# A change to a kernel

A Trainium2 kernel in Tile for eight cores. Each change is traced through the code before it is run; then its result is given, and at the end why.

## The inputs

From the reference program:

~~~python
kernel_name = 'mk_decoder_preln_d1_seqx_r4_195fe3'
~~~

The reference program's inputs, by name, type and shape, before any split over the cores:

~~~text
x: bfloat16 [16, 128, 1024]
ctx_4096: bfloat16 [16, 128, 1024]
L0_attn_Wq: bfloat16 [1024, 1024]
L0_attn_Wk: bfloat16 [1024, 256]
L0_attn_Wv: bfloat16 [1024, 256]
L0_attn_Wo: bfloat16 [1024, 1024]
L0_ffn_W_res: bfloat16 [16, 1024]
L0_ffn_W_pre: bfloat16 [4, 1024]
L0_ffn_W_post: bfloat16 [4, 1024]
L0_ffn_H_res_base: bfloat16 [4, 4]
L0_ffn_H_pre_base: bfloat16 [4]
L0_ffn_H_post_base: bfloat16 [4]
L0_ffn_gate: bfloat16 [1]
L0_ffn_W_branch: bfloat16 [256, 256]
~~~

## The kernel

This version passes the check below.

~~~python
import numpy as np
import ml_dtypes
from concourse import mybir
F32 = mybir.dt.float32
BF = mybir.dt.bfloat16
ALU = mybir.AluOpType
AF = mybir.ActivationFunctionType
X = mybir.AxisListType.X
NEG = -1.0e9
CORES = [list(range(8))]
def input_shard_spec():
    s = (("core_a", "core_b", "hbm"), None, None)
    return {"x": s, "ctx_4096": s}
def _consts():
    n = 128
    t = np.arange(n)
    I = np.eye(n)
    def fwd(freqs, even):
        m = np.zeros((n, n))
        ang = 2 * np.pi * np.outer(t, freqs) / n
        m[:, :64] = np.cos(ang)
        m[:, 64:] = -np.sin(ang)
        if even:
            m[:, 64] = (-1.0) ** t
        return m
    fe = np.arange(64)
    fo = np.arange(64) + 0.5
    Fe, Fo = fwd(fe, True), fwd(fo, False)
    sw = np.concatenate([np.arange(64, 128), np.arange(64)])
    def inv(freqs, even, conj_first, scale):
        g1 = np.zeros((n, n))
        g2 = np.zeros((n, n))
        ang = 2 * np.pi * np.outer(freqs, t) / n
        c, s = np.cos(ang) * 2 / n, np.sin(ang) * 2 / n
        g1[:64], g1[64:] = c, c
        sgn = 1.0 if conj_first else -1.0
        g2[:64], g2[64:] = sgn * s, -sgn * s
        if even:
            g1[0] = 1.0 / n
            g1[64] = (-1.0) ** t / n
            g2[0] = 0
            g2[64] = 0
        return g1 * scale, g2 * scale
    G1, G2 = inv(fe, True, True, 1.0)
    Ge1, Ge2 = inv(fe, True, False, 0.5)
    Go1, Go2 = inv(fo, False, False, 0.5)
    D = I.copy()
    D[127, :] -= 1.0
    sel = np.zeros((n, n))
    sel[127, :] = 1.0
    R = np.zeros((n, n))
    for b in range(4):
        for d in range(16):
            R[b * 32 + d + 16, b * 32 + d] = -1.0
            R[b * 32 + d, b * 32 + d + 16] = 1.0
    invf = 1.0 / (500000.0 ** (np.arange(0, 32, 2) / 32.0))
    ang = np.outer(np.tile(invf, 8), t)
    cos, sin = np.cos(ang), np.sin(ang)
    mN = np.where(t[None, :] > t[:, None], NEG, 0.0)
    mT = mN.T
    first = dict(ident=I, R=R, cos=cos, sin=sin, D=D, Fe=Fe, Fesw=Fe[:, sw], Fo=Fo, Fosw=Fo[:, sw])
    second = dict(mN=mN, mT=mT, G1=G1, G2=G2, Ge1=Ge1, Ge2=Ge2, Go1=Go1, Go2=Go2, sel=sel)
    return first, second
def kernel(tc, ins, outs):
    nc = tc.nc
    V, S, T, G = nc.vector, nc.scalar, nc.tensor, nc.gpsimd
    out = outs[0]
    first, second = _consts()
    pools = []
    def bfarr(d):
        return np.concatenate([d[k] for k in d], axis=1).astype(ml_dtypes.bfloat16)
    import contextlib
    with contextlib.ExitStack() as es:
        cp = es.enter_context(tc.sbuf_pool(name="cp", bufs=1))
        wk = es.enter_context(tc.sbuf_pool(name="wk", bufs=2))
        big = es.enter_context(tc.sbuf_pool(name="big", bufs=1))
        wqp = es.enter_context(tc.sbuf_pool(name="wqp", bufs=2))
        psA = es.enter_context(tc.psum_pool(name="psA", bufs=2))
        psB = es.enter_context(tc.psum_pool(name="psB", bufs=4))
        def pb(dt=F32):
            w = 512 if dt == F32 else 1024
            return psB.tile([128, w], dt, name="pb")
        S.preload_act_table_set("natural_log_exp_and_others")
        x = cp.tile([128, 2, 1024], BF, name="x")
        for b in range(2):
            nc.sync.dma_start(x[:, b], ins["x"][b])
        cst1 = cp.tile([128, 128 * len(first)], BF, name="cst1")
        c1 = nc.inline_tensor(bfarr(first), name="cst_first")
        G.dma_start(cst1[:], c1[:, :])
        cst2 = cp.tile([128, 128 * len(second)], BF, name="cst2")
        c2 = nc.inline_tensor(bfarr(second), name="cst_second")
        C = {}
        for i, k in enumerate(first):
            C[k] = cst1[:, i * 128 : (i + 1) * 128]
        for i, k in enumerate(second):
            C[k] = cst2[:, i * 128 : (i + 1) * 128]
        ident = C["ident"]
        ctx = cp.tile([128, 2, 1024], BF, name="ctx")
        for b in range(2):
            G.dma_start(ctx[:, b], ins["ctx_4096"][b])
        G.dma_start(cst2[:], c2[:, :])
        wkk = cp.tile([128, 8, 256], BF, name="wkk")
        nc.sync.dma_start(wkk[:], ins["L0_attn_Wk"][:, :].rearrange("(a p) n -> p a n", p=128))
        wqv = ins["L0_attn_Wq"][:, :].rearrange("(a p) n -> p a n", p=128)
        wq2 = big.tile([128, 8, 2, 4, 128], BF, name="wq2", offset=16384)
        for a in range(4):
            wq = wqp.tile([128, 2, 1024], BF, name="wq")
            nc.sync.dma_start(wq[:], wqv[:, 2 * a : 2 * a + 2])
            for i in range(2):
                for h in range(2):
                    V.tensor_copy(wq2[:, 2 * a + i, h].rearrange("p j (r d) -> p j r d", r=4), wq[:, i, 512 * h : 512 * h + 512].rearrange("p (r j d) -> p j r d", r=4, j=4))
        wv = cp.tile([128, 8, 256], BF, name="wv")
        nc.sync.dma_start(wv[:], ins["L0_attn_Wv"][:, :].rearrange("(a p) n -> p a n", p=128))
        wo = big.tile([128, 8, 1024], BF, name="wo", offset=0)
        wov = ins["L0_attn_Wo"][:, :].rearrange("(h r j d) n -> r d h j n", h=2, r=4, j=4, d=32)
        for r in range(4):
            for h in range(2):
                nc.sync.dma_start(wo[32 * r : 32 * r + 32, 4 * h : 4 * h + 4], wov[r][:, h])
        wb = cp.tile([128, 2, 256], BF, name="wb")
        nc.sync.dma_start(wb[:], ins["L0_ffn_W_branch"][:, :].rearrange("(a p) n -> p a n", p=128))
        wc = cp.tile([24, 1024], BF, name="wc")
        nc.sync.dma_start(wc[0:16], ins["L0_ffn_W_res"][:, :])
        nc.sync.dma_start(wc[16:20], ins["L0_ffn_W_pre"][:, :])
        nc.sync.dma_start(wc[20:24], ins["L0_ffn_W_post"][:, :])
        base = cp.tile([128, 25], BF, name="base")
        nc.sync.dma_start(base[:, 0:16], ins["L0_ffn_H_res_base"][:, :].flatten().partition_broadcast(128))
        nc.sync.dma_start(base[:, 16:20], ins["L0_ffn_H_pre_base"][:].partition_broadcast(128))
        nc.sync.dma_start(base[:, 20:24], ins["L0_ffn_H_post_base"][:].partition_broadcast(128))
        nc.sync.dma_start(base[:, 24:25], ins["L0_ffn_gate"][:].partition_broadcast(128))
        kz = cp.tile([128, 2, 4, 256], BF, name="kz")
        G.memset(kz[:], 0.0)
        vz = cp.tile([128, 2, 2, 4, 160], BF, name="vz")
        G.memset(vz[:], 0.0)
        oz = cp.tile([128, 4, 160], BF, name="oz")
        G.memset(oz[:], 0.0)
        G.memset(oz[:, :, 0:32], 1.0)
        ozf = oz[:].rearrange("p r c -> p (r c)")
        eps = cp.tile([128, 2], F32, name="eps")
        G.memset(eps[:, 0:1], 1e-5)
        G.memset(eps[:, 1:2], 1.1920929e-07)
        def mm(o, l, r, start, stop, **kw):
            T.matmul(o, l, r, start=start, stop=stop, skip_group_check=True, **kw)
        def ln_stats(src, tag):
            st = wk.tile([128, 2, 6], F32, name="st")
            for h in range(2):
                V.bn_stats(st[:, h], src[:, 512 * h : 512 * h + 512])
            mv = wk.tile([128, 2], F32, name="mv")
            V.bn_aggr(mv[:], st[:])
            lv = wk.tile([128, 1], F32, name="lv")
            S.activation(lv[:], mv[:, 1:2], AF.Ln, bias=eps[:, 0:1])
            rs = wk.tile([128, 1], F32, name="rs" + tag)
            S.activation(rs[:], lv[:], AF.Exp, scale=-0.5)
            nmr = wk.tile([128, 1], F32, name="nmr" + tag)
            V.scalar_tensor_tensor(nmr[:], mv[:, 0:1], -1.0, rs[:], ALU.mult, ALU.mult)
            return mv, rs, nmr
        xT = cp.tile([128, 8, 2, 128], BF, name="xT")
        for b in range(2):
            mv, rs, nmr = ln_stats(x[:, b], "1")
            xh = wk.tile([128, 1024], BF, name="xh", tag="s1")
            V.tensor_scalar(xh[:], x[:, b], rs[:], nmr[:], ALU.mult, ALU.add)
            pt = pb(BF)
            for k in range(8):
                T.transpose(pt[:, 128 * k : 128 * k + 128], xh[:, 128 * k : 128 * k + 128], ident)
            S.copy(xT[:, :, b], pt[:].rearrange("p (k t) -> p k t", k=8))
        Vs = {}
        for nm in ("Fe", "Fesw", "Fo", "Fosw"):
            Vs[nm] = cp.tile([128, 2, 1024], BF, name="V" + nm)
        for b in range(2):
            vp = wk.tile([128, 1024], BF, name="vp", tag="s2")
            for h in range(2):
                sl = slice(512 * h, 512 * h + 512)
                p = pb()
                mm(p[:], C["D"], ctx[:, b, sl], True, True)
                V.tensor_copy(vp[:, sl], p[:])
            for i, nm in enumerate(Vs):
                for h in range(2):
                    sl = slice(512 * h, 512 * h + 512)
                    p = pb()
                    mm(p[:], C[nm], vp[:, sl], True, True)
                    if i % 2:
                        S.copy(Vs[nm][:, b, sl], p[:])
                    else:
                        V.tensor_copy(Vs[nm][:, b, sl], p[:])
        cosb = C["cos"].unsqueeze(1).to_broadcast([128, 4, 128])
        sinb = C["sin"].unsqueeze(1).to_broadcast([128, 4, 128])
        qT = cp.tile([128, 8, 256], BF, name="qT")
        def rope(pq, dst):
            qr = wk.tile([128, 512], BF, name="qr")
            S.copy(qr[:], pq[:])
            q3 = qr[:].rearrange("p (m t) -> p m t", t=128)
            qc = wk.tile([128, 512], BF, name="qc")
            qs = wk.tile([128, 512], BF, name="qs")
            V.tensor_tensor(qc[:].rearrange("p (m t) -> p m t", t=128), q3, cosb, op=ALU.mult)
            V.tensor_tensor(qs[:].rearrange("p (m t) -> p m t", t=128), q3, sinb, op=ALU.mult)
            pr = pb()
            mm(pr[:], ident, qc[:], True, False)
            mm(pr[:], C["R"], qs[:], False, True)
            dst(pr)
        pk = pb()
        for hf in range(2):
            for a in range(8):
                mm(pk[:, 256 * hf : 256 * hf + 256], wkk[:, a, 128 * hf : 128 * hf + 128], xT[:, a].rearrange("p b t -> p (b t)"), a == 0, a == 7)
        def dk(pr):
            for r in range(4):
                o = kz[32 * r : 32 * r + 32, :, r]
                i = pr[32 * r : 32 * r + 32].rearrange("p (h t) -> p h t", h=2)
                if r % 2:
                    S.copy(o, i)
                else:
                    V.tensor_copy(o, i)
        rope(pk, dk)
        for m2 in range(4):
            pq = pb()
            for mi in range(2):
                m = 2 * m2 + mi
                for a in range(8):
                    mm(pq[:, 256 * mi : 256 * mi + 256], wq2[:, a, m // 4, m % 4], xT[:, a].rearrange("p b t -> p (b t)"), a == 0, a == 7)
            def dq(pr, m2=m2):
                S.copy(qT[:, 2 * m2 : 2 * m2 + 2], pr[:].rearrange("p (m t) -> p m t", m=2))
            rope(pq, dq)
        for b in range(2):
            pv = pb()
            for a in range(8):
                mm(pv[:, 0:256], xT[:, a, b], wv[:, a], a == 0, a == 7)
            S.copy(vz[:, b, :, :, 0:32], pv[:, 0:256].rearrange("p (h r d) -> p h r d", h=2, r=4))
        wcT = cp.tile([128, 8, 24], BF, name="wcT")
        pw = pb(BF)
        for k in range(8):
            T.transpose(pw[:, 24 * k : 24 * k + 24], wc[0:24, 128 * k : 128 * k + 128], ident[0:24, 0:24])
        V.tensor_copy(wcT[:], pw[:, 0:192].rearrange("p (k n) -> p k n", k=8))
        g1 = cp.tile([128, 4], F32, name="g1")
        V.tensor_scalar(g1[:, 0:1], base[:, 24:25], -80.0, None, ALU.max)
        S.activation(g1[:, 1:2], g1[:, 0:1], AF.Exp, scale=-1.0)
        V.tensor_scalar(g1[:, 2:3], g1[:, 1:2], 1.0, None, ALU.add)
        V.reciprocal(g1[:, 3:4], g1[:, 2:3])
        gi = cp.tile([128, 16], F32, name="gi")
        G.memset(gi[:], 0.0)
        omg = cp.tile([128, 1], F32, name="omg")
        V.tensor_scalar(omg[:], g1[:, 3:4], -1.0, 1.0, ALU.mult, ALU.add)
        for i in range(4):
            V.tensor_copy(gi[:, 5 * i : 5 * i + 1], omg[:])
        SC = 1.0 / np.sqrt(32.0)
        x1s, Hs, outb = {}, {}, {}
        def attention(b):
            bs = slice(128 * b, 128 * b + 128)
            negm = wk.tile([128, 2, 4, 4], BF, name="negm")
            PT = wk.tile([128, 8, 512], BF, name="PT")
            ctxT = wk.tile([128, 8, 128], BF, name="ctxT")
            mN = C["mN"].unsqueeze(1).to_broadcast([128, 4, 128])
            mT = C["mT"].unsqueeze(1).to_broadcast([128, 4, 128])
            for hf in range(2):
                for j in range(4):
                    p = pb()
                    mm(p[:].rearrange("p (r k) -> p r k", r=4), ident, mN, True, False)
                    mm(p[:].rearrange("p (r k) -> p r k", r=4), qT[:, 4 * hf + j, bs], kz[:, hf, :, bs], False, True)
                    V.tensor_reduce(negm[:, hf, j], p[:].rearrange("p (r k) -> p r k", r=4), axis=X, op=ALU.max, negate=True)
            for hf in range(2):
                for r in range(4):
                    g = 4 * hf + r
                    p = pb()
                    p3 = p[:].rearrange("p (j q) -> p j q", j=4)
                    mm(p3, ident, mT, True, False)
                    mm(p3, kz[:, hf, r, bs], qT[:, 4 * hf : 4 * hf + 4, bs], False, False)
                    for j in range(4):
                        mm(p[:, 128 * j : 128 * j + 128], negm[:, hf, j, r : r + 1].to_broadcast([128, 128]), ident, False, j == 3)
                    S.activation(PT[:, g], p[:], AF.Exp, scale=SC)
                pc = pb()
                ps = pb()
                vzf = vz[:, b, hf].rearrange("p r c -> p (r c)")
                for r in range(4):
                    mm(pc[:], vzf[:, 128 * r : 128 * r + 128], PT[:, 4 * hf + r], r == 0, r == 3)
                    mm(ps[:], ozf[:, 128 * r : 128 * r + 128], PT[:, 4 * hf + r], r == 0, r == 3)
                lns = wk.tile([128, 512], F32, name="lns")
                S.activation(lns[:], ps[:], AF.Ln)
                rin = wk.tile([128, 512], F32, name="rin")
                S.activation(rin[:], lns[:], AF.Exp, scale=-1.0)
                V.tensor_tensor(ctxT[:, 4 * hf : 4 * hf + 4].rearrange("p j q -> p (j q)"), pc[:], rin[:], op=ALU.mult)
            px = psA.tile([128, 1024], F32, name="pa")
            for h in range(2):
                sl = slice(512 * h, 512 * h + 512)
                mm(px[:, sl], ident, x[:, b, sl], True, False)
                for m in range(8):
                    mm(px[:, sl], ctxT[:, m], wo[:, m, sl], False, m == 7)
            mv, rs, nmr = ln_stats(px, "2")
            x2h = wk.tile([128, 1024], BF, name="x2h", tag="s2")
            S.activation(x2h[:], px[:], AF.Identity, bias=nmr[:], scale=rs[:])
            x1 = wk.tile([128, 1024], BF, name="x1")
            V.tensor_copy(x1[:], px[:])
            x1s[b] = (x1, x2h)
        def xattn(b):
            x1, x2h = x1s[b]
            A = wk.tile([128, 1024], BF, name="A")
            Bp = wk.tile([128, 1024], BF, name="Bp")
            for h in range(2):
                sl = slice(512 * h, 512 * h + 512)
                p = pb()
                mm(p[:], C["Fe"], x2h[:, sl], True, True)
                qf = wk.tile([128, 512], BF, name="qf")
                S.copy(qf[:], p[:])
                V.tensor_tensor(A[:, sl], qf[:], Vs["Fe"][:, b, sl], op=ALU.mult)
                V.tensor_tensor(Bp[:, sl], qf[:], Vs["Fesw"][:, b, sl], op=ALU.mult)
            W = wk.tile([128, 1024], BF, name="W")
            for h in range(2):
                p = pb()
                for c in range(4):
                    ct = 4 * h + c
                    cs = slice(128 * ct, 128 * ct + 128)
                    mm(p[:, 128 * c : 128 * c + 128], A[:, cs], C["G1"], True, False)
                    mm(p[:, 128 * c : 128 * c + 128], Bp[:, cs], C["G2"], False, True)
                p3 = p[:].rearrange("p (c l) -> p c l", c=4)
                T9 = wk.tile([128, 4, 9], F32, name="T9")
                R = wk.tile([128, 4, 128], F32, name="R")
                for c in range(4):
                    V.max(T9[:, c, 0:8], p3[:, c])
                    V.match_replace(R[:, c], T9[:, c, 0:8], p3[:, c], -3.0e38)
                V.tensor_reduce(T9[:, :, 8], R[:], axis=X, op=ALU.max)
                d9 = wk.tile([128, 4, 9], F32, name="d9")
                V.tensor_tensor(d9[:], T9[:], T9[:, :, 0:1].to_broadcast([128, 4, 9]), op=ALU.subtract)
                e9 = wk.tile([128, 4, 9], F32, name="e9")
                S.activation(e9[:], d9[:], AF.Exp)
                s9 = wk.tile([128, 4], F32, name="s9")
                V.tensor_reduce(s9[:], e9[:], axis=X, op=ALU.add)
                l9 = wk.tile([128, 4], F32, name="l9")
                S.activation(l9[:], s9[:], AF.Ln)
                nb = wk.tile([128, 4], F32, name="nb")
                V.scalar_tensor_tensor(nb[:], T9[:, :, 0], -1.0, l9[:], ALU.mult, ALU.subtract)
                E = wk.tile([128, 4, 128], BF, name="E")
                for c in range(4):
                    S.activation(E[:, c], p3[:, c], AF.Exp, bias=nb[:, c : c + 1])
                    V.scalar_tensor_tensor(W[:, 512 * h + 128 * c : 512 * h + 128 * c + 128], p3[:, c], T9[:, c, 8:9], E[:, c], ALU.is_ge, ALU.mult)
            WT = wk.tile([128, 1024], BF, name="WT")
            pt = pb(BF)
            for k in range(8):
                T.transpose(pt[:, 128 * k : 128 * k + 128], W[:, 128 * k : 128 * k + 128], ident)
            S.copy(WT[:], pt[:])
            px = psA.tile([128, 1024], F32, name="pa")
            for h in range(2):
                sl = slice(512 * h, 512 * h + 512)
                mm(px[:, sl], ident, x1[:, sl], True, False)
                mm(px[:, sl], C["sel"], ctx[:, b, sl], False, False)
                for f in ("e", "o"):
                    p = pb()
                    mm(p[:], C["F" + f], WT[:, sl], True, True)
                    wf = wk.tile([128, 512], BF, name="wf")
                    S.copy(wf[:], p[:])
                    for i, sw in ((1, ""), (2, "sw")):
                        pr = wk.tile([128, 512], BF, name="pr%d" % i)
                        V.tensor_tensor(pr[:], wf[:], Vs["F" + f + sw][:, b, sl], op=ALU.mult)
                        mm(px[:, sl], C["G%s%d" % (f, i)], pr[:], False, f == "o" and i == 2)
            Hs[b] = px
        def ffn_a(b):
            px = Hs[b]
            mv, rs, nmr = ln_stats(px, "3")
            x3 = wk.tile([128, 1024], BF, name="x3")
            S.activation(x3[:], px[:], AF.Identity, bias=nmr[:], scale=rs[:])
            s3 = wk.tile([128, 4], F32, name="s3")
            V.scalar_tensor_tensor(s3[:, 0:1], mv[:, 1:2], rs[:], rs[:], ALU.mult, ALU.mult)
            S.activation(s3[:, 1:2], s3[:, 0:1], AF.Ln, bias=eps[:, 1:2])
            S.activation(s3[:, 2:3], s3[:, 1:2], AF.Exp, scale=-0.5)
            pt = pb(BF)
            for k in range(8):
                T.transpose(pt[:, 128 * k : 128 * k + 128], x3[:, 128 * k : 128 * k + 128], ident)
            x3T = wk.tile([128, 1024], BF, name="x3T", tag="s1")
            S.copy(x3T[:], pt[:])
            pl = pb()
            for k in range(8):
                mm(pl[:, 0:24], x3T[:, 128 * k : 128 * k + 128], wcT[:, k], k == 0, k == 7)
            L = wk.tile([128, 24], F32, name="L")
            V.scalar_tensor_tensor(L[:], pl[:, 0:24], s3[:, 2:3], base[:, 0:24], ALU.mult, ALU.add)
            L44 = L[:, 0:16].rearrange("p (i j) -> p i j", i=4)
            rm = wk.tile([128, 6], F32, name="rm")
            V.tensor_reduce(rm[:], L[:].rearrange("p (i j) -> p i j", i=6), axis=X, op=ALU.max)
            Z1 = wk.tile([128, 24], F32, name="Z1")
            V.tensor_tensor(Z1[:].rearrange("p (i j) -> p i j", i=6), L[:].rearrange("p (i j) -> p i j", i=6), rm[:].unsqueeze(2).to_broadcast([128, 6, 4]), op=ALU.subtract)
            E1 = wk.tile([128, 24], F32, name="E1")
            S.activation(E1[:, 0:16], Z1[:, 0:16], AF.Exp, scale=10.0)
            S.activation(E1[:, 16:24], Z1[:, 16:24], AF.Exp)
            r1 = wk.tile([128, 6], F32, name="r1")
            V.tensor_reduce(r1[:], E1[:].rearrange("p (i j) -> p i j", i=6), axis=X, op=ALU.add)
            r2 = wk.tile([128, 6], F32, name="r2")
            V.reciprocal(r2[:], r1[:])
            cm = wk.tile([128, 4], F32, name="cm")
            V.tensor_reduce(cm[:], Z1[:, 0:16].rearrange("p (i j) -> p j i", i=4), axis=X, op=ALU.max)
            Z2 = wk.tile([128, 16], F32, name="Z2")
            Z24 = Z2[:].rearrange("p (i j) -> p i j", i=4)
            V.tensor_tensor(Z24, Z1[:, 0:16].rearrange("p (i j) -> p i j", i=4), cm[:].unsqueeze(1).to_broadcast([128, 4, 4]), op=ALU.subtract)
            E2 = wk.tile([128, 16], F32, name="E2")
            S.activation(E2[:], Z2[:], AF.Exp, scale=10.0)
            hpp = wk.tile([128, 8], F32, name="hpp")
            V.tensor_tensor(hpp[:].rearrange("p (i j) -> p i j", i=2), E1[:, 16:24].rearrange("p (i j) -> p i j", i=2), r2[:, 4:6].unsqueeze(2).to_broadcast([128, 2, 4]), op=ALU.mult)
            E3 = wk.tile([128, 16], F32, name="E3")
            V.tensor_tensor(E3[:].rearrange("p (i j) -> p i j", i=4), E2[:].rearrange("p (i j) -> p i j", i=4), r2[:, 0:4].unsqueeze(2).to_broadcast([128, 4, 4]), op=ALU.mult)
            c1 = wk.tile([128, 4], F32, name="c1")
            V.tensor_reduce(c1[:], E3[:].rearrange("p (i j) -> p j i", i=4), axis=X, op=ALU.add)
            c2 = wk.tile([128, 4], F32, name="c2")
            V.reciprocal(c2[:], c1[:])
            P = wk.tile([128, 16], F32, name="P")
            V.tensor_tensor(P[:].rearrange("p (i j) -> p i j", i=4), E3[:].rearrange("p (i j) -> p i j", i=4), c2[:].unsqueeze(1).to_broadcast([128, 4, 4]), op=ALU.mult)
            V.tensor_scalar(P[:], P[:], 1.0e-16, None, ALU.max)
            PI = wk.tile([128, 16], F32, name="PI")
            V.reciprocal(PI[:], P[:])
            P4 = P[:].rearrange("p (i j) -> p i j", i=4)
            PI4 = PI[:].rearrange("p (i j) -> p i j", i=4)
            rr = wk.tile([128, 4, 3], F32, name="rr")
            V.tensor_tensor(rr[:], P4[:, :, 0:3], PI4[:, :, 1:4], op=ALU.mult)
            rri = wk.tile([128, 3], F32, name="rri")
            V.tensor_tensor(rri[:], P4[:, 3, 1:4], PI4[:, 3, 0:3], op=ALU.mult)
            kr = wk.tile([128, 4, 4], F32, name="kr")
            kc = wk.tile([128, 4, 4], F32, name="kc")
            V.memset(kr[:], 0.0)
            V.memset(kc[:], 0.0)
            V.tensor_tensor(kr[:, :, 1:4], rr[:], rri[:].unsqueeze(1).to_broadcast([128, 4, 3]), op=ALU.mult)
            PT4 = P[:].rearrange("p (i j) -> p j i", i=4)
            PIT4 = PI[:].rearrange("p (i j) -> p j i", i=4)
            cc = wk.tile([128, 4, 3], F32, name="cc")
            V.tensor_tensor(cc[:], PT4[:, :, 0:3], PIT4[:, :, 1:4], op=ALU.mult)
            cci = wk.tile([128, 3], F32, name="cci")
            V.tensor_tensor(cci[:], PT4[:, 3, 1:4], PIT4[:, 3, 0:3], op=ALU.mult)
            V.tensor_tensor(kc[:, :, 1:4], cc[:], cci[:].unsqueeze(1).to_broadcast([128, 4, 3]), op=ALU.mult)
            vr = wk.tile([128, 4, 4], F32, name="vr")
            V.tensor_copy(vr[:], P4[:, 3].unsqueeze(1).to_broadcast([128, 4, 4]))
            ab = wk.tile([128, 8], F32, name="ab")
            V.tensor_scalar(ab[:, 0:4], PI4[:, :, 3], P[:, 15:16], None, ALU.mult)
            V.tensor_copy(ab[:, 4:8], PI4[:, 3, :])
            dpre = wk.tile([128, 4, 128], BF, name="dpre")
            dpost = wk.tile([128, 4, 128], BF, name="dpost")
            for n in range(4):
                G.tensor_scalar(dpre[:, n], ident, hpp[:, n : n + 1], None, ALU.mult)
            for n in range(4):
                G.tensor_scalar(dpost[:, n], ident, hpp[:, 4 + n : 5 + n], None, ALU.mult)
            pp = pb()
            for c in range(2):
                for n in range(4):
                    mm(pp[:, 128 * c : 128 * c + 128], x3[:, 256 * n + 128 * c : 256 * n + 128 * c + 128], dpre[:, n], n == 0, n == 3)
            xp = wk.tile([128, 256], BF, name="xp")
            S.copy(xp[:], pp[:, 0:256])
            py = pb()
            for c in range(2):
                mm(py[:, 0:256], xp[:, 128 * c : 128 * c + 128], wb[:, c], c == 0, c == 1)
            y = wk.tile([128, 256], BF, name="y")
            S.copy(y[:], py[:, 0:256])
            for n in range(4):
                mm(px[:, 256 * n : 256 * n + 256], dpost[:, n], y[:], False, False)
            Hs[b] = (px, x3, P, kr, kc, vr, ab)
        def sink_step(b, it):
            px, x3, P, kr, kc, vr, ab = Hs[b]
            s1 = wk.tile([128, 4, 4], F32, name="s1")
            V.tensor_tensor_scan(s1[:].rearrange("p i j -> p (i j)"), kr[:].rearrange("p i j -> p (i j)"), vr[:].rearrange("p i j -> p (i j)"), initial=0.0, op0=ALU.mult, op1=ALU.add)
            ur = wk.tile([128, 4, 4], F32, name="ur")
            V.reciprocal(ur[:], s1[:, :, 3].unsqueeze(1).to_broadcast([128, 4, 4]))
            s2 = wk.tile([128, 4, 4], F32, name="s2")
            V.tensor_tensor_scan(s2[:].rearrange("p i j -> p (i j)"), kc[:].rearrange("p i j -> p (i j)"), ur[:].rearrange("p i j -> p (i j)"), initial=0.0, op0=ALU.mult, op1=ALU.add)
            vn = wk.tile([128, 4, 4], F32, name="vn")
            V.reciprocal(vn[:], s2[:, :, 3].unsqueeze(1).to_broadcast([128, 4, 4]))
            Hs[b] = (px, x3, P, kr, kc, vn, ab)
            Hs[b, "u"] = ur
        def ffn_b(b):
            px, x3, P, kr, kc, vr, ab = Hs[b]
            ur = Hs[b, "u"]
            uv = wk.tile([128, 8], F32, name="uv")
            V.tensor_tensor(uv[:, 0:4], ur[:, 0], ab[:, 0:4], op=ALU.mult)
            V.tensor_tensor(uv[:, 4:8], vr[:, 0], ab[:, 4:8], op=ALU.mult)
            H = wk.tile([128, 4, 4], F32, name="H")
            V.tensor_tensor(H[:], P[:].rearrange("p (i j) -> p i j", i=4), uv[:, 0:4].unsqueeze(2).to_broadcast([128, 4, 4]), op=ALU.mult)
            H2 = wk.tile([128, 4, 4], F32, name="H2")
            V.tensor_tensor(H2[:], H[:], uv[:, 4:8].unsqueeze(1).to_broadcast([128, 4, 4]), op=ALU.mult)
            H3 = wk.tile([128, 16], F32, name="H3")
            V.scalar_tensor_tensor(H3[:], H2[:].rearrange("p i j -> p (i j)"), g1[:, 3:4], gi[:], ALU.mult, ALU.add)
            dg = wk.tile([128, 16, 128], BF, name="dg")
            for k in range(16):
                if k % 5 in (1, 3):
                    S.activation(dg[:, k], ident, AF.Copy, scale=H3[:, k : k + 1])
                else:
                    V.tensor_scalar(dg[:, k], ident, H3[:, k : k + 1], None, ALU.mult)
            ob = mine[:, b]
            for i in range(4):
                for j in range(4):
                    mm(px[:, 256 * i : 256 * i + 256], dg[:, 4 * i + j], x3[:, 256 * j : 256 * j + 256], False, j == 3)
                if i % 2:
                    S.copy(ob[:, 256 * i : 256 * i + 256], px[:, 256 * i : 256 * i + 256])
                else:
                    V.tensor_copy(ob[:, 256 * i : 256 * i + 256], px[:, 256 * i : 256 * i + 256])
        for b in range(2):
            attention(b)
        for b in range(2):
            xattn(b)
        for b in range(2):
            ffn_a(b)
        for it in range(49):
            for b in range(2):
                sink_step(b, it)
        every = big.tile([128, 8, 2, 1024], BF, name="every", offset=0)
        mine = cp.tile([128, 2, 1024], BF, name="mine")
        for b in range(2):
            ffn_b(b)
        with tc.collective(replica_groups=CORES, shared_outs=[every[:]], sems=1) as cc:
            (recv,) = cc.sems
            cc.remote_dma_broadcast_einops(every[:].rearrange("p r b n -> p r (b n)"), mine[:].rearrange("p b n -> p (b n)"), remote_sem=recv, repeat="R p f -> S p R f")
            cc.wait_inc(recv, 16, acquire=[every[:]])
        nc.sync.dma_start(out[:, :, :].rearrange("(r b) p n -> p r b n", b=2), every[:])
~~~

## The check

Each version is built for the chip and then run in the instruction-level simulator with its race detector on. The run must end, and the outputs must be finite and agree with the reference within bounds. A version can fail by a data race, a semaphore race, a deadlock, NaN or inf, wrong values, a read of memory that it has not written, or a refusal by the build. The simulator fills memory that was never written with NaN and refuses most reads of bytes that still belong to an earlier tile. Tile gives a tile its slot at its first write; tiles of one tag take their slots in the order in which the code first writes them, while other ready work may be reordered; a deadlock over slots is found when the kernel is built.

## Change 1, to the kernel above

~~~diff
--- before.py
+++ after.py
@@ -1,6 +1,7 @@
 import numpy as np
 import ml_dtypes
 from concourse import mybir
+from concourse import replica_groups as rg
 F32 = mybir.dt.float32
 BF = mybir.dt.bfloat16
 ALU = mybir.AluOpType
@@ -493,8 +494,16 @@
         mine = cp.tile([128, 2, 1024], BF, name="mine")
         for b in range(2):
             ffn_b(b)
-        with tc.collective(replica_groups=CORES, shared_outs=[every[:]], sems=1) as cc:
-            (recv,) = cc.sems
-            cc.remote_dma_broadcast_einops(every[:].rearrange("p r b n -> p r (b n)"), mine[:].rearrange("p b n -> p (b n)"), remote_sem=recv, repeat="R p f -> S p R f")
-            cc.wait_inc(recv, 16, acquire=[every[:]])
-        nc.sync.dma_start(out[:, :, :].rearrange("(r b) p n -> p r b n", b=2), every[:])
+        orr = out[:, :, :].rearrange("(r b) p n -> b p r n", b=2)
+        with tc.collective(replica_groups=CORES, shared_outs=[every[:]], sems=2) as cc:
+            for b in range(2):
+                for arm in tc.SwitchCoreId([mybir.EngineType.Pool, mybir.EngineType.SP], n=128):
+                    rank = arm.logical % 8
+                    dst = rg.logical_to_physical_core_id(arm.logical - rank, arm.node_id_4)
+                    peer = rg.CoreAddress.from_physical(dst)
+                    mask = rg.get_dma_mask_from_physical(arm.pa.phys, dst)
+                    cc.remote_dma(every[:, rank, b], mine[:, b], remote_sem=cc.sems[b], pid=peer.pnc, routing_id=peer.rid, dma_engine_mask=mask)
+                    if rank == 0:
+                        n = sum(bin(rg.get_dma_mask_from_physical(rg.logical_to_physical_core_id(arm.logical + r, arm.node_id_4), dst)).count("1") for r in range(8))
+                        cc.wait_inc(cc.sems[b], n, acquire=[every[:, :, b]])
+                        nc.sync.dma_start(orr[b], every[:, :, b])
~~~

### Trace

1. The diff, hunk by hunk.
- Hunk 1 imports `replica_groups as rg`. It touches no buffer.
- Hunk 2 removes the broadcast of `mine` into `every`, its one semaphore, `cc.wait_inc(recv, 16, ...)` and the single store to `out`. It adds the DRAM view `orr` and `sems=2`. For each `b` it adds a `tc.SwitchCoreId` over the Pool and SP engines with 128 arms. Each arm has one `cc.remote_dma` from `mine[:, b]` into `every[:, rank, b]` of the group's first core. Only the `rank == 0` arm holds a wait on `cc.sems[b]` for `n` and a store of `every[:, :, b]` to `orr[b]`. No PSUM bank and no pool tag changes.

2. Shapes and indices. `every` is `[128, 8, 2, 1024]` BF. `every[:, rank, b]` and `mine[:, b]` are both `[128, 1024]`, 2048 bytes a partition.
- rank 0, b 0 lands at bytes 0 to 2047.
- rank 3, b 1 lands at (3·2+1)·2048 = 14336, up to 16383.
- rank 7, b 1 lands at 30720, up to 32767.

The sixteen slices are disjoint and fill the 32 KiB tile. `"(r b) p n -> b p r n"` gives `orr[b]` as `[128, 8, 1024]`, with row (r b) = 2r + b. That is the mapping of the old `"(r b) p n -> p r b n"`, and it matches `every[:, :, b]`, also `[128, 8, 1024]`. The SBUF side has its partitions in dim 0 and a later step of 2048 elements, inside the row of 16384. The two stores write even and odd rows of `out`, so they do not overlap.

3. Who writes the source before it is read? `ffn_b(b)` fills `ob = mine[:, b]` in four pieces of 256 columns, i = 0 to 3, by `V.tensor_copy` and `S.copy`. Both calls stand before the collective. The `remote_dma` names `mine[:, b]` as its input, so Tile's tracking gives the read-after-write edge, as for any tile access.

4. The destination address. For arm 0, rank is 0 and `dst` is the physical id of logical 0, the core itself. For arm 5, rank is 5 and `arm.logical - rank` is 0. For arm 13, rank is 5 and the target is logical 8. For arm 127, rank is 7 and the target is 120. In the `rank == 0` arms the sum uses `arm.logical + r` up to 120 + 7 = 127, inside `n=128`. With `CORES = [list(range(8))]` the eight running cores all send to logical 0. The bodies of the `rg` helpers are left out.

5. Does the wait count equal what arrives? The sender uses `mask = rg.get_dma_mask_from_physical(arm.pa.phys, dst)`. The receiver sums the set bits of the same function over the eight sources with the same `dst`, so `n` is the total of engines named by the eight masks. The Trainium skill, page "DMA: Bandwidth & Descriptors", states that each participating engine posts one increment after its own data has landed. On that rule, one increment per mask bit gives exactly `n`.

The passing constant was 16 for eight senders, which is 2 per sender and not 16 per transfer. That belongs to a different call with no mask argument. It shows that a remote increment here is not fixed at 16 per sender, which fits a count that follows the engines used. It does not fix the count of `remote_dma`, whose increment lines are left out. What the printed lines do show is that both sides derive from one function. The sender passes `arm.pa.phys` and the receiver passes the converted logical id, two names for the same source core.

6. Can different increments meet one wait? The same page warns that two transfers in flight on one semaphore can fill each other's count. Here `cc.sems[0]` receives only the eight b = 0 sends and `cc.sems[1]` only the eight b = 1 sends. Each has one wait, for the full total. A fast core's b = 1 send arriving before a slow core's b = 0 send raises `sems[1]`, not `sems[0]`. Value `n` is reached only by all eight transfers, so `sems=2` closes this.

7. Is there a cycle of waits? On core 0 the program order is: send b 0, wait `sems[0]`, store b 0, send b 1, wait `sems[1]`, store b 1. Its own send precedes the wait that needs it, in both trips. Ranks 1 to 7 have two sends and no receive wait. Their progress needs `mine` and the readiness which comes with `shared_outs=[every[:]]` at the collective's entry and not after the waits. Core 0's b = 1 send stands behind the b = 0 wait, which the seven peers and its own first send satisfy. The chain is linear.

8. The overlay of `every`. It sits at `offset=0` over `wo` (bytes 0 to 16383) and `wq2` (16384 to 32767). May a remote write land while core 0 still reads them? The last reads are the `px` matmuls of `attention(1)` and the `pq` matmuls. The declaration `shared_outs=[every[:]]` is unchanged and covers the whole tile, and it is the line that makes senders wait for the receiver's buffer. On ranks 1 to 7 `every` is now neither written nor read.

9. The store against the landing writes. The b = 0 store reads slices (r, 0). It follows `cc.wait_inc(cc.sems[b], n, acquire=[every[:, :, b]])`, whose acquire names exactly the bytes read. While it runs, b = 1 sends may land in slices (r, 1). From step 2 these interleave at 2048-byte boundaries and share no byte: the store reads 0 to 2047 and 4096 to 6143, while writes go to 2048 to 4095 and 6144 to 8191. The store is issued on `nc.sync`, and SP is one of the two engines the switch names. A plain BF to BF SBUF-to-DRAM copy is legal on that queue.

10. What left with the removed block? One wait went, on every core, together with the store that every core made. Cores 1 to 7 no longer read `every`, so they need no receive wait. They also no longer write `out`. Core 0 writes all 16 rows. Whether the check reads `out` from core 0, from a shared tensor or from every core is not printed. The old kernel wrote the full result from every core, which suits any of these. The new one suits the first two. On the remote-write hang, the kernel's transposes are all `T.transpose`, not crossbar DMAs, so none is in flight.

11. Weighing. No certain fault follows from the printed lines. Three possibilities remain, in the order they would be met. The first is a build refusal of a wait, or of a store in one arm only, inside a switch within the collective. The second is an increment per transfer that differs from the mask's bit count, which would hang or race. The third is unwritten outputs on cores 1 to 7. Each rests on unseen lines. The riskiest new access is the b = 0 store running beside b = 1 landings: the per-batch semaphore and `acquire=[every[:, :, b]]` put it behind the b = 0 sends, and it shares no byte with the b = 1 landings (step 9). The forecast is a pass, held with moderate confidence.

Verdict before the run: it passes the check (chance of passing: 62 in 100).

### Result

The version passed the check.

## Why change 1 passed

A near version read memory that it had not written, or went out of bounds:

~~~text
concourse.bass_interp.WorkerFailure: Worker process crashed during simulation: 5 (exit code 1)
Worker 5 raised RuntimeError: Attempt to read data for sbuf tensor every_2122 (id: 622) accessed memory that's potentially conflicting with
- wq2_125 (line 106, id: 11)
- wo_152 (line 115, id: 17)
~~~

From that version to this one:

~~~diff
--- before.py
+++ after.py
@@ -498,5 +498,5 @@
         with tc.collective(replica_groups=CORES, shared_outs=[every[:]], sems=2) as cc:
             for b in range(2):
-                for arm in tc.SwitchCoreId([mybir.EngineType.Pool], n=128):
+                for arm in tc.SwitchCoreId([mybir.EngineType.Pool, mybir.EngineType.SP], n=128):
                     rank = arm.logical % 8
                     dst = rg.logical_to_physical_core_id(arm.logical - rank, arm.node_id_4)
@@ -507,4 +507,3 @@
                         n = sum(bin(rg.get_dma_mask_from_physical(rg.logical_to_physical_core_id(arm.logical + r, arm.node_id_4), dst)).count("1") for r in range(8))
                         cc.wait_inc(cc.sems[b], n, acquire=[every[:, :, b]])
-            for b in range(2):
-                nc.sync.dma_start(orr[b], every[:, :, b])
+                        nc.sync.dma_start(orr[b], every[:, :, b])
~~~

Every `cc.remote_dma` targets `dst`, the core at `arm.logical - rank`, so only rank 0's `every` is written. On ranks 1 to 7 those bytes still belong to `wo` (`offset=0`, 16384 bytes) and `wq2` (`offset=16384`, 16384 bytes). The rule is the check's and the message shows a case of it: most reads of bytes that still belong to an earlier tile are refused.

The line that keeps it right is `nc.sync.dma_start(orr[b], every[:, :, b])` standing under `if rank == 0:`, with `mybir.EngineType.SP` named in `tc.SwitchCoreId`, likely so that the store's queue branches too.

In the near version the store stood after the switch and ran on all eight cores. By the tools' source, a dependent after the join waits for the largest count over the arms and the join pads the other arms, so nothing hung. Worker 5, likely rank 4, read `every_2122`, whose slots r = 0 to 3 lie over `wo` and r = 4 to 7 over `wq2`, the two tiles in the message. The original kernel's all-core store was safe because the broadcast filled `every` on every core.

On rank 0, `acquire=[every[:, :, b]]` holds the store until `cc.sems[b]` has gained `n`, with one semaphore per `b`. The mask-based count on a chip: not run.

The trace in hindsight. Steps 8 and 10 decided it: ranks 1 to 7 neither write nor read `every`; step 9 closed rank 0's store.

Step 7 is false in "Core 0's b = 1 send stands behind the b = 0 wait". `cc.wait_inc` holds no engine by default; accesses to `every[:, :, 0]` wait, and that send touches `mine[:, 1]` and `every[:, 0, 1]`.

Steps 4 and 5 rested on left-out `rg` and `remote_dma` lines, step 8 on the unprinted working of `shared_outs`. The result settles step 11's three doubts for the simulator: the build accepts the arm, `n` is met, and the check accepts `out` written by rank 0 alone.

To carry over. When a broadcast becomes a gather to one core, list for each rank who writes the destination tile, and check that every read of it sits inside the receiving rank's arm, above all where the tile overlays earlier tiles by `offset`.
